# A change to a kernel

A Trainium2 kernel in Tile. Each change is traced through the code before it is run; then its result is given, and at the end why.

## The kernel

This version passes the check below.

~~~python
import math
from contextlib import ExitStack
import concourse.bass as bass
import concourse.tile as tile
from concourse import mybir
from concourse._compat import with_exitstack
from concourse.masks import make_identity
F32 = mybir.dt.float32
FR = mybir.dt.float32r
BF = mybir.dt.bfloat16
I32 = mybir.dt.int32
AF = mybir.ActivationFunctionType
ALU = mybir.AluOpType
AX = mybir.AxisListType
P = 128
EPS = 1e-5
EXP_LN = "natural_log_exp_and_others"
ROUND = 12582912.0
TWO_PI = 2.0 * math.pi
HALF_DOWN = 0.49999997
MOE_ACT = (1, 3, 5, 7)
QKV_ACT = (1, 3, 5, 7)
XP_BUFS, PART_BUFS, HS_BUFS, DA_BUFS = 2, 3, 3, 3
WAVE, PHASE, BQ, BK, BV, BCONV, DSKIP, ALOG, NCOLS = 0, 1, 2, 3, 4, 5, 7, 9, 41
BO, BOUT, GATES, WAVER, BDT, KCONV, NROWS = 0, 128, 256, 272, 400, 656, 1680
@with_exitstack
def macaron_kernel(
    ctx: ExitStack,
    tc: tile.TileContext,
    x_in: bass.AP,
    gate_w: bass.AP,
    expert_w: bass.AP,
    wqkvo: bass.AP,
    proj_w: bass.AP,
    o_w: bass.AP,
    sim_w: bass.AP,
    in_w: bass.AP,
    x_w: bass.AP,
    dt_w: bass.AP,
    out_w: bass.AP,
    cols_in: bass.AP,
    rows_in: bass.AP,
    out: bass.AP,
):
    nc = tc.nc
    B, S, C = x_in.shape
    J = S // P
    NE0 = gate_w.shape[1]
    NE1 = sim_w.shape[1]
    HD1 = 64
    W3 = 3 * HD1
    NH = 2
    NS = 16
    DTR = 64
    const = ctx.enter_context(tc.tile_pool(name="const", bufs=1))
    small = ctx.enter_context(tc.tile_pool(name="small", bufs=3))
    lnp = ctx.enter_context(tc.tile_pool(name="lnp", bufs=2))
    dram = ctx.enter_context(tc.tile_pool(name="dram", bufs=2, space=bass.MemoryType.DRAM))
    f32 = lambda ap: ap.bitcast(F32)
    last = [None]
    def chain(i):
        if last[0] is not None:
            tc.add_manual_dep(
                i.ins,
                last[0],
                mybir.DependencyInfo(mybir.DependencyClass.NoSync, mybir.DependencyReason.DATA),
                reason="table order",
            )
        last[0] = i.ins.name
    def act(*args, **kwargs):
        chain(nc.scalar.activation(*args, **kwargs))
    def keep_exp_ln():
        chain(nc.scalar.preload_act_table_set(EXP_LN))
    def weave(parts):
        steps = []
        for i, (start, end, n, gen) in enumerate(parts):
            steps += [(start + (end - start) * k / n, i, gen) for k in range(n)]
        for _, _, gen in sorted(steps, key=lambda v: v[:2]):
            next(gen)
        for _, _, _, gen in parts:
            assert next(gen, None) is None
    xs = [const.tile([P, J, C], F32, tag=f"x{b}", name=f"x{b}") for b in range(B)]
    def load_x(b):
        nc.sync.dma_start(xs[b], x_in[b].rearrange("(j p) c -> p j c", p=P))
    def load(pool, name, src, tag=None):
        t = pool.tile(list(src.shape), F32, tag=tag or name, name=name)
        nc.sync.dma_start(t, src)
        return t
    load_x(0)
    gw = load(const, "gw", gate_w)
    keep_exp_ln()
    ident = const.tile([P, P], F32, tag="ident", name="ident")
    make_identity(nc, ident)
    ident_bf = const.tile([P, P], BF, tag="ident_bf", name="ident_bf")
    nc.vector.tensor_copy(ident_bf, ident)
    ones = const.tile([P, P], F32, tag="ones", name="ones")
    nc.gpsimd.memset(ones, 1.0)
    half_pi = const.tile([P, 1], F32, tag="half_pi", name="half_pi")
    nc.gpsimd.memset(half_pi, math.pi / 2)
    mask = const.tile([P, P], BF, tag="mask", name="mask")
    nc.gpsimd.memset(mask, 0.0)
    nc.gpsimd.affine_select(
        out=mask, in_=mask, compare_op=ALU.is_ge, fill=-1e30, base=0, pattern=[[-1, P]], channel_multiplier=1
    )
    rank_i = const.tile([P, J, NE1], I32, tag="rank_i", name="rank_i")
    nc.gpsimd.iota(rank_i, pattern=[[0, J], [-1, NE1]], base=NE1, channel_multiplier=0)
    rank = const.tile([P, J, NE1], F32, tag="rank", name="rank")
    nc.vector.tensor_copy(rank, rank_i)
    def split_into(hi, lo, src):
        nc.scalar.copy(hi, src)
        nc.vector.tensor_sub(lo, src, f32(hi))
    def parts_of(pool, shape, name):
        return [pool.tile(shape, FR, tag=f"{name}_{i}", name=f"{name}_{i}") for i in ("hi", "lo")]
    def split(pool, src, name):
        both = parts_of(pool, list(src.shape), name)
        split_into(*both, src)
        return both
    def product3(out, lhs, rhs, first=True, final=True):
        for k, (a, b) in enumerate(((0, 0), (0, 1), (1, 0))):
            nc.tensor.matmul(out, lhsT=lhs[a], rhs=rhs[b], start=first and k == 0, stop=final and k == 2)
    def rsqrt(v, name, up=0):
        y = small.tile([P, J], F32, tag="rs_y", name=f"y_{name}")
        a = small.tile([P, J], F32, tag="rs_a", name=f"a_{name}")
        act(a, v, AF.Ln, scale=float(2.0 ** (2 * up)))
        act(y, a, AF.Exp, scale=-0.5)
        if up:
            nc.vector.tensor_scalar_mul(y, y, float(2.0**up))
        n = small.tile([P, J], F32, tag="rs_n", name=f"n_{name}")
        nc.vector.tensor_mul(n, v, y)
        nc.vector.tensor_mul(n, n, y)
        nc.vector.tensor_scalar(n, n, -0.5, 1.5, ALU.mult, ALU.add)
        nc.vector.tensor_mul(y, y, n)
        return y
    def layernorm_t(b, name, pt, whole=False, dest=None, lo_engine=None):
        x = xs[b]
        st = small.tile([P, J, 6], F32, tag="ln_st", name=f"st_{name}")
        mv = small.tile([P, J, 2], F32, tag="ln_mv", name=f"mv_{name}")
        for j in range(J):
            nc.vector.bn_stats(st[:, j, :], x[:, j, :])
        for j in range(J):
            nc.vector.bn_aggr(mv[:, j, :], st[:, j, :])
        ve = small.tile([P, J], F32, tag="ln_ve", name=f"ve_{name}")
        nc.vector.tensor_scalar_add(ve, mv[:, :, 1], EPS)
        rstd = rsqrt(ve, f"ln_{name}")
        off = small.tile([P, J], F32, tag="ln_off", name=f"off_{name}")
        nc.vector.scalar_tensor_tensor(off, mv[:, :, 0], -1.0, rstd, ALU.mult, ALU.mult)
        xn = lnp.tile([P, J, C], F32, tag="xn", name=f"xn_{name}", bufs=1)
        for j in range(J):
            nc.scalar.activation(
                xn[:, j, :], x[:, j, :], AF.Identity, bias=off[:, j : j + 1], scale=rstd[:, j : j + 1]
            )
            nc.tensor.transpose(pt[:, j * P : (j + 1) * P], xn[:, j, :], ident)
        if dest is None:
            dest = [lnp.tile([P, S], FR, tag=f"x{i}", name=f"x{i}_{name}", bufs=XP_BUFS) for i in "hl"]
        nc.scalar.copy(dest[0], pt)
        xnT = None
        if whole:
            xnT = lnp.tile([P, S], F32, tag="xnT", name=f"xnT_{name}", bufs=1)
            nc.scalar.copy(xnT, pt)
            nc.gpsimd.tensor_sub(dest[1], xnT, f32(dest[0]))
        else:
            nc.vector.tensor_sub(dest[1], pt, f32(dest[0]))
        return dest, xnT, mv, rstd
    def tok(parts, j):
        return [t[:, j * P : (j + 1) * P] for t in parts]
    def bc(v, n):
        return v.unsqueeze(2).to_broadcast([P, J, n])
    def first_max(lg, n, name):
        m = small.tile([P, J], F32, tag=f"{name[:2]}m", name=f"m_{name}")
        nc.vector.tensor_reduce(m, lg, AX.X, ALU.max)
        oh = small.tile([P, J, n], F32, tag=f"{name[:2]}oh{n}", name=f"oh_{name}")
        nc.vector.tensor_tensor(oh, lg, bc(m, n), ALU.is_equal)
        rk = rank[:, :, NE1 - n :]
        nc.vector.tensor_mul(oh, oh, rk)
        r = small.tile([P, J], F32, tag="top_r", name=f"r_{name}")
        nc.vector.tensor_reduce(r, oh, AX.X, ALU.max)
        nc.vector.tensor_tensor(oh, rk, bc(r, n), ALU.is_equal)
        return m, oh
    def top2(lg, n, name):
        m1, oh1 = first_max(lg, n, f"t1{name}")
        rest = small.tile([P, J, n], F32, tag=f"rest{n}", name=f"rest_{name}")
        nc.vector.scalar_tensor_tensor(rest, oh1, -1e30, lg, ALU.mult, ALU.add)
        m2, oh2 = first_max(rest, n, f"t2{name}")
        return m1, oh1, m2, oh2
    MOE_STEPS = 3 + 2 * J
    def moe(pool, psum, b, name):
        x = xs[b]
        xp, xnT, _, _ = layernorm_t(b, name, psum("tr", [P, S], f"ptx_{name}"), whole=True)
        yield
        pl = psum("tr", [P, J, NE0], f"pl_{name}")
        for j in range(J):
            nc.tensor.matmul(pl[:, j, :], lhsT=xnT[:, j * P : (j + 1) * P], rhs=gw, start=True, stop=True)
        lg = small.tile([P, J, NE0], F32, tag="lg0", name=f"lg_{name}")
        nc.scalar.copy(lg, pl)
        m1, oh1, m2, oh2 = top2(lg, NE0, name)
        e = small.tile([P, J], F32, tag="moe_e", name=f"e_{name}")
        nc.vector.tensor_sub(e, m2, m1)
        act(e, e, AF.Exp)
        r = small.tile([P, J], F32, tag="moe_r", name=f"r_{name}")
        nc.vector.tensor_scalar(r, e, 1.0, 2.0, ALU.add, ALU.mult)
        nc.vector.reciprocal(r, r)
        nc.vector.tensor_mul(e, e, r)
        nc.vector.tensor_mul(oh1, oh1, bc(r, NE0))
        nc.vector.tensor_mul(oh2, oh2, bc(e, NE0))
        w = small.tile([P, J, NE0], F32, tag="moe_w", name=f"w_{name}")
        nc.vector.tensor_add(w, oh1, oh2)
        yield
        sums = {}
        half = NE0 // 2
        for h in range(2):
            for j in range(J):
                pe = psum("mm", [P, half, C], f"pe_{name}_{j}_{h}")
                product3(
                    pe.rearrange("p e c -> p (e c)"), tok(xp, j), [t[:, h * 512 : (h + 1) * 512] for t in ew]
                )
                for i in range(half):
                    k = h * half + i
                    if k in MOE_ACT:
                        if k not in sums:
                            sums[k] = pool.tile(
                                [P, J, C], F32, tag="my" if sums else "my0", name=f"my_{name}_{k}", bufs=4 if sums else 2
                            )
                        nc.scalar.activation(sums[k][:, j, :], pe[:, i, :], AF.Copy, scale=w[:, j, k : k + 1])
                    else:
                        nc.vector.scalar_tensor_tensor(
                            x[:, j, :], pe[:, i, :], w[:, j, k : k + 1], x[:, j, :], ALU.mult, ALU.add
                        )
                yield
            for k in MOE_ACT[1:]:
                if k // half == h:
                    nc.gpsimd.tensor_add(sums[MOE_ACT[0]], sums[MOE_ACT[0]], sums[k])
        nc.gpsimd.tensor_add(x, x, sums[MOE_ACT[0]])
        yield
    PHASE_STEPS = 5 + 2 * J
    def phase_attention(pool, psum, b):
        xp, xnT, _, _ = layernorm_t(b, f"pa{b}", psum("tr", [P, S], f"ptx_pa{b}"), whole=True)
        yield
        angles = []
        for i in range(2):
            pq = psum("mm", [P, S], f"pq_{b}_{i}")
            product3(pq, [t[:, i, :] for t in wqk], xp)
            turn = pool.tile([P, S], F32, tag="turn", name=f"turn_{b}_{i}")
            nc.scalar.activation(turn, pq, AF.Identity, bias=shift[:, i : i + 1])
            n = pool.tile([P, S], F32, tag="whole", name=f"n_{b}_{i}", bufs=1)
            nc.vector.tensor_scalar(n, turn, ROUND, ROUND, ALU.add, ALU.subtract)
            f = pool.tile([P, S], F32, tag="frac", name=f"f_{b}_{i}")
            nc.vector.tensor_sub(f, turn, n)
            nc.gpsimd.tensor_scalar(f, f, HALF_DOWN, -HALF_DOWN, ALU.min, ALU.max)
            a = pool.tile([P, S], F32, tag="absf", name=f"a_{b}_{i}")
            nc.scalar.activation(a, f, AF.Abs)
            angles.append((f, a))
            yield
        po = psum("mm", [P, J, C], f"po_{b}")
        for j in range(J):
            nc.tensor.matmul(po[:, j, :], lhsT=xnT[:, j * P : (j + 1) * P], rhs=wvo, start=True, stop=True)
        vo = pool.tile([P, J, C + 1], F32, tag="vo", name=f"vo_{b}")
        nc.vector.tensor_add(vo[:, :, :C], po, bvo.unsqueeze(1).to_broadcast([P, J, C]))
        nc.gpsimd.memset(vo[:, :, C : C + 1], 1.0)
        yield
        hi = pool.tile([P, 4, S], FR, tag="trig_hi", name=f"trig_hi_{b}")
        lo = pool.tile([P, 4, S], FR, tag="trig_lo", name=f"trig_lo_{b}")
        for i, (f, a) in enumerate(angles):
            for k, (src, kw) in enumerate(((f, dict(scale=TWO_PI)), (a, dict(scale=-TWO_PI, bias=half_pi)))):
                t = pool.tile([P, S], F32, tag="trig", name=f"trig_{b}_{i}_{k}")
                act(t, src, AF.Sin, **kw)
                nc.scalar.copy(hi[:, 2 * i + k, :], t)
                nc.gpsimd.tensor_sub(lo[:, 2 * i + k, :], t, f32(hi[:, 2 * i + k, :]))
        keep_exp_ln()
        yield
        eT = pool.tile([P, J, S], F32, tag="eT", name=f"eT_{b}")
        for j in range(J):
            pc = psum("mm", [P, S], f"pc_{b}_{j}")
            for i in range(2):
                product3(
                    pc,
                    [t[:, 2 + i, j * P : (j + 1) * P] for t in (hi, lo)],
                    [t[:, i, :] for t in (hi, lo)],
                    first=i == 0,
                    final=i == 1,
                )
            act(eT[:, j, :], pc, AF.Exp, scale=1.0 / math.sqrt(P))
            yield
        for q in range(J):
            pz = psum("acc", [P, C + 1], f"pz_{b}_{q}")
            for j in range(J):
                nc.tensor.matmul(
                    pz, lhsT=eT[:, j, q * P : (q + 1) * P], rhs=vo[:, j, :], start=j == 0, stop=j == J - 1
                )
            r = small.tile([P, 1], F32, tag="pa_r", name=f"par_{b}_{q}")
            nc.vector.reciprocal(r, pz[:, C : C + 1])
            nc.vector.scalar_tensor_tensor(xs[b][:, q, :], pz[:, :C], r, xs[b][:, q, :], ALU.mult, ALU.add)
            yield
    GATE_STEPS = 3
    QKV_STEPS = NE1 // 2 * 2 + 1
    ATT_STEPS = 1 + 2 * J + NE1 // 2 + 1
    def expert_gates(pool, psum, b, name, held):
        xp, xnT, mv, rstd = layernorm_t(b, name, psum("tr", [P, S], f"ptx_{name}"), whole=True)
        ss = small.tile([P, J], F32, tag="ea_ss", name=f"ss_{name}")
        nc.vector.tensor_mul(ss, rstd, rstd)
        nc.vector.tensor_mul(ss, ss, mv[:, :, 1])
        nc.vector.tensor_scalar(ss, ss, float(C), 1e-24, ALU.mult, ALU.max)
        rn = rsqrt(ss, f"ea_{name}", up=20)
        yield
        pl = psum("tr", [P, J, NE1], f"pl_{name}")
        for j in range(J):
            nc.tensor.matmul(pl[:, j, :], lhsT=xnT[:, j * P : (j + 1) * P], rhs=simn, start=True, stop=True)
        lg = small.tile([P, J, NE1], F32, tag="lg1", name=f"lg_{name}")
        nc.vector.tensor_mul(lg, pl, bc(rn, NE1))
        nc.vector.tensor_sub(lg, lg, sg.unsqueeze(1).to_broadcast([P, J, NE1]))
        m1, oh1, _, oh2 = top2(lg, NE1, name)
        gm = small.tile([P, J], F32, tag="gm", name=f"gm_{name}")
        nc.vector.tensor_scalar_max(gm, m1, 0.0)
        off = small.tile([P, J], F32, tag="off", name=f"off_{name}")
        nc.vector.tensor_scalar(off, m1, 0.0, None, ALU.is_le)
        nc.vector.tensor_add(oh1, oh1, oh2)
        nc.vector.tensor_mul(oh1, oh1, bc(off, NE1))
        on = small.tile([P, J, NE1], F32, tag="on", name=f"on_{name}")
        nc.vector.scalar_tensor_tensor(on, lg, 0.0, oh1, ALU.is_gt, ALU.add)
        rw = small.tile([P, J, NE1], F32, tag="rw", name=f"rw_{name}")
        nc.vector.scalar_tensor_tensor(rw, lg, 0.0, bc(gm, NE1), ALU.max, ALU.subtract)
        act(rw, rw, AF.Exp)
        nc.vector.tensor_mul(rw, rw, on)
        rs = small.tile([P, J], F32, tag="rs", name=f"rs_{name}")
        nc.vector.tensor_reduce(rs, rw, AX.X, ALU.add)
        nc.vector.reciprocal(rs, rs)
        nc.vector.tensor_mul(rw, rw, bc(rs, NE1))
        yield
        rw2 = pool.tile([P, J, P], F32, tag="rw2", name=f"rw2_{name}", bufs=1)
        nc.gpsimd.memset(rw2, 0.0)
        nc.vector.tensor_copy(rw2[:, :, :NE1].bitcast(FR), rw)
        nc.vector.tensor_sub(rw2[:, :, NE1 : 2 * NE1], rw, rw2[:, :, :NE1])
        prw = psum("tr", [P, S], f"prw_{name}")
        for j in range(J):
            nc.tensor.transpose(prw[:, j * P : (j + 1) * P], rw2[:, j, :], ident)
        rwT = pool.tile([P, S], FR, tag="rwT", name=f"rwT_{name}")
        nc.scalar.copy(rwT, prw)
        held[name] = xp, rw, rwT
        yield
    def expert_qkv(pool, psum, b, name, held):
        xp, rw, rwT = held[name]
        qkv = pool.tile([P, J, W3], F32, tag="qkv", name=f"qkv_{name}")
        sums = None
        for h in range(NE1 // 2):
            parts = None
            for j in range(J):
                pp = psum("mm", [P, 2, W3], f"pp_{name}_{j}_{h}")
                product3(
                    pp.rearrange("p e w -> p (e w)"),
                    tok(xp, j),
                    [t[:, h * 2 * W3 : (h + 1) * 2 * W3] for t in pw],
                )
                if h in QKV_ACT:
                    if parts is None:
                        parts = [
                            pool.tile([P, J, W3], F32, tag="part", name=f"part_{name}_{h}_{i}", bufs=PART_BUFS)
                            for i in range(2)
                        ]
                    for i in range(2):
                        k = 2 * h + i
                        nc.scalar.activation(parts[i][:, j, :], pp[:, i, :], AF.Copy, scale=rw[:, j, k : k + 1])
                else:
                    for i in range(2):
                        k = 2 * h + i
                        if k == 0:
                            nc.vector.tensor_scalar_mul(qkv[:, j, :], pp[:, i, :], rw[:, j, k : k + 1])
                        else:
                            nc.vector.scalar_tensor_tensor(
                                qkv[:, j, :], pp[:, i, :], rw[:, j, k : k + 1], qkv[:, j, :], ALU.mult, ALU.add
                            )
                if j == 1:
                    yield
            if parts is not None:
                if sums is None:
                    sums = pool.tile([P, J, W3], F32, tag="sums", name=f"sums_{name}", bufs=1)
                    nc.gpsimd.tensor_add(sums, parts[0], parts[1])
                else:
                    nc.gpsimd.tensor_add(sums, sums, parts[0])
                    nc.gpsimd.tensor_add(sums, sums, parts[1])
            yield
        vv = pool.tile([P, J, 2, HD1], F32, tag="vv", name=f"vv_{name}", bufs=1)
        nc.gpsimd.tensor_add(
            vv,
            qkv[:, :, 2 * HD1 :].unsqueeze(2).to_broadcast([P, J, 2, HD1]),
            sums[:, :, 2 * HD1 :].unsqueeze(2).to_broadcast([P, J, 2, HD1]),
        )
        nc.gpsimd.tensor_add(qkv[:, :, : 2 * HD1], qkv[:, :, : 2 * HD1], sums[:, :, : 2 * HD1])
        held[name] = qkv, vv, rwT
        yield
    def expert_attend(pool, psum, b, name, held, store):
        x = xs[b]
        qkv, vv, rwT = held.pop(name)
        qkT = pool.tile([HD1, 2, S], F32, tag="qkT", name=f"qkT_{name}", bufs=1)
        for i in range(2):
            pt = psum("tr", [HD1, S], f"pqk_{name}_{i}")
            for j in range(J):
                nc.tensor.transpose(pt[:, j * P : (j + 1) * P], qkv[:, j, i * HD1 : (i + 1) * HD1], ident)
            nc.scalar.activation(qkT[:, i, :], pt, AF.Copy, scale=1.0 if i else 1.0 / math.sqrt(HD1))
        yield
        den = small.tile([P, J], F32, tag="den", name=f"den_{name}")
        pat = psum("acc", [P, S], f"pat_{name}")
        for q in range(J):
            n = (q + 1) * P
            psc = psum("mm", [P, S], f"psc_{name}_{q}")
            nc.tensor.matmul(psc[:, :n], lhsT=qkT[:, 0, q * P : n], rhs=qkT[:, 1, :n], start=True, stop=False)
            nc.tensor.matmul(psc[:, q * P : n], lhsT=ident_bf, rhs=mask, start=False, stop=True)
            nm = small.tile([P, 1], F32, tag="nm", name=f"nm_{name}_{q}")
            nc.vector.tensor_reduce(nm, psc[:, :n], AX.X, ALU.max, negate=True)
            s = pool.tile([P, S], F32, tag="s", name=f"s_{name}_{q}")
            act(s[:, :n], psc[:, :n], AF.Exp, bias=nm, accum_out=den[:, q : q + 1])
            yield
            ptr = psum("tr", [P, S], f"ptr_{name}_{q}")
            for k in range(q + 1):
                nc.tensor.transpose(ptr[:, k * P : (k + 1) * P], s[:, k * P : (k + 1) * P], ident)
            sT = pool.tile([P, S], F32, tag="sT", name=f"sT_{name}_{q}")
            nc.scalar.copy(sT[:, :n], ptr[:, :n])
            for k in range(q + 1):
                nc.tensor.matmul(
                    pat[:, q * P : n],
                    lhsT=vv[:, k].rearrange("p i d -> p (i d)"),
                    rhs=sT[:, k * P : (k + 1) * P],
                    start=k == 0,
                    stop=k == q,
                )
            yield
        atT = pool.tile([P, S], F32, tag="atT", name=f"atT_{name}", bufs=1)
        nc.scalar.copy(atT, pat)
        nc.vector.tensor_scalar_mul(den, den, 2.0)
        nc.vector.reciprocal(den, den)
        po = psum("acc", [P, J, C], f"po_{name}")
        for m in range(NE1 // 2):
            pm = psum("mm", [P, S], f"pm_{name}_{m}")
            nc.tensor.matmul(pm, lhsT=sel[:, m, :], rhs=rwT, start=True, stop=True)
            mixed = pool.tile([P, S], F32, tag="mixed", name=f"mixed_{name}_{m}", bufs=3)
            nc.vector.tensor_mul(mixed, pm, atT)
            for j in range(J):
                nc.tensor.matmul(
                    po[:, j, :],
                    lhsT=mixed[:, j * P : (j + 1) * P],
                    rhs=ow[:, m, :],
                    start=(m, j) == (0, 0),
                    stop=(m, j) == (NE1 // 2 - 1, J - 1),
                    skip_group_check=True,
                )
            yield
        for j in range(J):
            nc.vector.scalar_tensor_tensor(
                x[:, j, :], po[:, j, :], den[:, j : j + 1], x[:, j, :], ALU.mult, ALU.add
            )
        if store:
            nc.sync.dma_start(out[b].rearrange("(j p) c -> p j c", p=P), x)
        yield
    PRE_STEPS = 9
    SCAN_STEPS = NS * NH
    POST_STEPS = 3
    def scan_prepare(pool, psum, b, held):
        xpad = [pool.tile([P, S + 4], FR, tag=f"xpad{i}", name=f"xpad{i}_{b}", bufs=1) for i in range(2)]
        for t in xpad:
            nc.gpsimd.memset(f32(t)[:, 0:1], 0.0)
            nc.gpsimd.memset(f32(t)[:, S + 1 :], 0.0)
        layernorm_t(b, f"ss{b}", psum("tr", [P, S], f"ptx_ss{b}"), dest=[t[:, 1 : S + 1] for t in xpad])
        xp = [t[:, 1 : S + 1] for t in xpad]
        yield
        u = pool.tile([P, NH, S], F32, tag="u", name=f"u_{b}")
        for h in range(NH):
            px = psum("mm", [P, S], f"px_{b}_{h}")
            for k in range(4):
                product3(
                    px,
                    [t[:, k, h * P : (h + 1) * P] for t in wconv],
                    [t[:, k : k + S] for t in xpad],
                    first=k == 0,
                    final=k == 3,
                )
            nc.scalar.activation(u[:, h, :], px, AF.Identity, bias=cols[:, BCONV + h : BCONV + h + 1])
            yield
        z = pool.tile([P, J, NH * P], F32, tag="z", name=f"z_{b}")
        for i in range(2):
            pz = psum("mm", [P, 2, NH * P], f"pres_{b}_{i}")
            for k in range(2):
                product3(pz[:, k, :], tok(xp, 2 * i + k), wres)
            nc.scalar.copy(z[:, 2 * i : 2 * i + 2, :], pz)
            yield
        pbc = psum("mm", [P, S], f"pbc_{b}")
        product3(pbc, [t[:, P:] for t in wx], xp)
        br = pool.tile([P, S], FR, tag="br", name=f"br_{b}")
        nc.scalar.copy(br, pbc)
        nc.vector.tensor_sub(br[32 : 32 + NS], pbc[32 : 32 + NS], f32(br[32 : 32 + NS]))
        cr = pool.tile([P, S], F32, tag="cr", name=f"cr_{b}", bufs=1)
        nc.scalar.copy(cr[64 : 64 + NS], pbc[64 : 64 + NS])
        cd = dram.tile([NS, S], F32, tag="cd", name=f"cd_{b}")
        nc.sync.dma_start(cd, cr[64 : 64 + NS])
        pd = psum("mm", [P, S], f"pd_{b}")
        product3(pd, [t[:, :P] for t in wx], xp)
        dr = pool.tile([P, S], FR, tag="cr", name=f"dr_{b}", bufs=1)
        nc.scalar.copy(dr, pd)
        nc.vector.tensor_sub(dr[DTR:], pd[DTR:], f32(dr[DTR:]))
        yield
        act(u, u, AF.Silu)
        act(z, z, AF.Silu)
        keep_exp_ln()
        yield
        dl = pool.tile([P, NH, S], F32, tag="dl", name=f"dl_{b}")
        du = pool.tile([P, NH, S], F32, tag="du", name=f"du_{b}")
        held[b] = u, z, dl, du, br, cd
        for h in range(NH):
            pz = psum("mm", [P, S], f"pdt_{b}_{h}")
            cs = slice(h * P, (h + 1) * P)
            nc.tensor.matmul(pz, lhsT=wdt[0][:, cs], rhs=dr, start=True, stop=False)
            nc.tensor.matmul(pz, lhsT=wdt[1][:DTR, cs], rhs=dr[:DTR], start=False, stop=False)
            nc.tensor.matmul(pz, lhsT=bdt[:, cs], rhs=ones2[:, 0:1].to_broadcast([2, S]), start=False, stop=True)
            e = pool.tile([P, S], F32, tag="sp_e", name=f"spe_{b}_{h}", bufs=1)
            w = pool.tile([P, S], F32, tag="sp_w", name=f"spw_{b}_{h}", bufs=1)
            nc.scalar.activation(e, pz, AF.Abs)
            act(e, e, AF.Exp, scale=-1.0)
            nc.scalar.activation(w, e, AF.Identity, bias=ones[:, 0:1])
            nc.vector.scalar_tensor_tensor(e, w, -1.0, e, ALU.add, ALU.subtract)
            act(w, w, AF.Ln)
            nc.vector.scalar_tensor_tensor(w, pz, 0.0, w, ALU.max, ALU.add)
            nc.gpsimd.tensor_sub(dl[:, h, :], w, e)
            nc.gpsimd.tensor_mul(du[:, h, :], dl[:, h, :], u[:, h, :])
            yield
    def scan_states(pool, psum, b, held):
        u, z, dl, du, br, cd = held[b]
        ys = [psum("ys", [P, 2, NH * P], f"ys_{b}_{i}") for i in range(2)]
        held[b] = u, z, ys
        for n in range(NS):
            cn = pool.tile([P, S], F32, tag="cn", name=f"cn_{b}_{n}", bufs=3)
            nc.sync.dma_start(cn, cd[n : n + 1, :].to_broadcast([P, S]))
            hs = pool.tile([P, NH, S], F32, tag="hs", name=f"hs_{b}_{n}", bufs=HS_BUFS)
            for h in range(NH):
                db = psum("d", [P, S], f"db_{b}_{n}_{h}")
                nc.tensor.matmul(
                    db, lhsT=eyeb[:, n : n + 1].to_broadcast([P, P]), rhs=br, start=True, stop=True
                )
                da = pool.tile([P, S], F32, tag="da", name=f"da_{b}_{n}_{h}", bufs=DA_BUFS)
                act(da, dl[:, h, :], AF.Exp, scale=a_neg[:, h * NS + n : h * NS + n + 1])
                nc.vector.tensor_mul(db, db, du[:, h, :])
                nc.vector.tensor_tensor_scan(hs[:, h, :], da, db, 0.0, ALU.mult, ALU.add)
                if h == 0:
                    yield
            nc.gpsimd.tensor_mul(hs, hs, cn.unsqueeze(1).to_broadcast([P, NH, S]))
            for j in range(J):
                for h in range(NH):
                    nc.tensor.matmul(
                        ys[j // 2][:, j % 2, h * P : (h + 1) * P],
                        lhsT=hs[:, h, j * P : (j + 1) * P],
                        rhs=ident,
                        is_transpose=True,
                        start=(n, j % 2, h) == (0, 0, 0),
                        stop=False,
                        skip_group_check=True,
                    )
            yield
    def scan_finish(pool, psum, b, held):
        u, z, ys = held.pop(b)
        for j in range(J):
            for h in range(NH):
                nc.tensor.matmul(
                    ys[j // 2][:, j % 2, h * P : (h + 1) * P],
                    lhsT=u[:, h, j * P : (j + 1) * P],
                    rhs=dskip[:, h, :],
                    start=False,
                    stop=(j % 2, h) == (1, 1),
                    skip_group_check=True,
                )
        for i in range(2):
            nc.vector.tensor_mul(z[:, 2 * i : 2 * i + 2, :], ys[i], z[:, 2 * i : 2 * i + 2, :])
        yield
        yzT = u
        for h in range(NH):
            pt = psum("tr", [P, S], f"pyz_{b}_{h}")
            for j in range(J):
                nc.tensor.transpose(pt[:, j * P : (j + 1) * P], z[:, j, h * P : (h + 1) * P], ident)
            nc.scalar.copy(yzT[:, h, :], pt)
        yield
        po = psum("acc", [P, J, C], f"pso_{b}")
        nc.tensor.matmul(
            po, lhsT=ones2, rhs=bout.unsqueeze(1).to_broadcast([2, J, C]), start=True, stop=False, skip_group_check=True
        )
        for j in range(J):
            for h in range(NH):
                nc.tensor.matmul(
                    po[:, j, :],
                    lhsT=yzT[:, h, j * P : (j + 1) * P],
                    rhs=wout[:, h, :],
                    start=False,
                    stop=(j, h) == (J - 1, NH - 1),
                    skip_group_check=True,
                )
        nc.vector.tensor_add(xs[b], po, xs[b])
        yield
    cols = load(const, "cols", cols_in)
    const2 = ctx.enter_context(tc.tile_pool(name="const2", bufs=1))
    first = ExitStack()
    const1 = first.enter_context(tc.tile_pool(name="const1", bufs=1))
    ROWS1 = WAVER + P
    ps0 = tc.tile_pool(name="ps0", bufs=1, space=bass.MemoryType.PSUM)
    with tc.tile_pool(name="stage1", bufs=1) as stage, ps0 as pool0:
        ew = split(const1, load(stage, "ew", expert_w), "ew")
        for b in range(1, B):
            load_x(b)
        rows = stage.tile([P, ROWS1], F32, tag="rows", name="rows")
        nc.sync.dma_start(rows, rows_in[:, :ROWS1].to_broadcast([P, ROWS1]))
        wa = load(stage, "wa", wqkvo)
        simw = load(stage, "simw", sim_w)
        inv_row = stage.tile([P, P], F32, tag="inv_row", name="inv_row")
        nc.vector.tensor_scalar_add(inv_row, rows[:, WAVER : WAVER + P], 1e-8)
        nc.vector.reciprocal(inv_row, inv_row)
        nc.vector.tensor_scalar_mul(inv_row, inv_row, 1.0 / TWO_PI)
        wqk_raw = stage.tile([P, 2, P], F32, tag="wqk_raw", name="wqk_raw")
        nc.vector.tensor_mul(wqk_raw, wa[:, 0:2, :], inv_row.unsqueeze(1).to_broadcast([P, 2, P]))
        wqk = split(const1, wqk_raw, "wqk")
        inv_w = const.tile([P, 1], F32, tag="inv_w", name="inv_w")
        nc.vector.tensor_scalar_add(inv_w, cols[:, WAVE : WAVE + 1], 1e-8)
        nc.vector.reciprocal(inv_w, inv_w)
        shift = const.tile([P, 2], F32, tag="shift", name="shift")
        for i, c in enumerate((BQ, BK)):
            nc.vector.scalar_tensor_tensor(
                shift[:, i : i + 1], cols[:, c : c + 1], inv_w, cols[:, PHASE : PHASE + 1], ALU.mult, ALU.add
            )
        nc.vector.tensor_scalar_mul(shift, shift, 1.0 / TWO_PI)
        pvo = pool0.tile([P, 2, P], F32, tag="pvo", name="pvo")
        nc.tensor.matmul(pvo[:, 0, :], lhsT=wa[:, 2, :], rhs=wa[:, 3, :], start=True, stop=True)
        nc.tensor.matmul(
            pvo[:, 1, :], lhsT=cols[:, BV : BV + 1].to_broadcast([P, P]), rhs=wa[:, 3, :], start=True, stop=True
        )
        wvo = const1.tile([P, P], F32, tag="wvo", name="wvo")
        nc.vector.tensor_copy(wvo, pvo[:, 0, :])
        bvo = const1.tile([P, P], F32, tag="bvo", name="bvo")
        nc.vector.tensor_add(bvo, pvo[:, 1, :], rows[:, BO : BO + P])
        simn = const.tile([P, NE1], F32, tag="simn", name="simn")
        sq = small.tile([P, NE1], F32, tag="sq", name="sq")
        nc.vector.tensor_mul(sq, simw, simw)
        pn = pool0.tile([P, NE1], F32, tag="pn", name="pn")
        nc.tensor.matmul(pn, lhsT=ones, rhs=sq, start=True, stop=True)
        nrm = small.tile([P, NE1], F32, tag="nrm", name="nrm")
        act(nrm, pn, AF.Sqrt)
        nc.vector.tensor_scalar_max(nrm, nrm, 1e-12)
        nc.vector.reciprocal(nrm, nrm)
        nc.vector.tensor_mul(simn, simw, nrm)
        keep_exp_ln()
        sg = const.tile([P, NE1], F32, tag="sg", name="sg")
        act(sg, rows[:, GATES : GATES + NE1], AF.Exp, scale=-1.0)
        nc.vector.tensor_scalar_add(sg, sg, 1.0)
        nc.vector.reciprocal(sg, sg)
        a_neg = const.tile([P, NH * NS], F32, tag="a_neg", name="a_neg")
        act(a_neg, cols[:, ALOG : ALOG + NH * NS], AF.Exp)
        nc.vector.tensor_scalar_mul(a_neg, a_neg, -1.0)
        sel = const.tile([P, NE1 // 2, P], FR, tag="sel", name="sel")
        eye2 = stage.tile([P, NE1], F32, tag="eye2", name="eye2")
        nc.vector.tensor_add(eye2, ident[:, :NE1], ident[:, NE1 : 2 * NE1])
        nc.vector.tensor_copy(
            sel.rearrange("e m (i d) -> e (m i) d", i=2), eye2.unsqueeze(2).to_broadcast([P, NE1, HD1])
        )
        eyeb = const.tile([P, NS], FR, tag="eyeb", name="eyeb")
        nc.vector.tensor_add(eyeb, ident[:, :NS], ident[:, 32 : 32 + NS])
        dskip = const.tile([P, NH, P], F32, tag="dskip", name="dskip")
        for h in range(NH):
            nc.vector.tensor_scalar_mul(dskip[:, h, :], ident, cols[:, DSKIP + h : DSKIP + h + 1])
        ones2 = const.tile([2, P], FR, tag="ones2", name="ones2")
        nc.vector.tensor_copy(ones2, ones[:2])
    pw = parts_of(const2, [P, NE1 * W3], "pw")
    wconv = parts_of(const2, [P, 4, NH * P], "wconv")
    wres = parts_of(const2, [P, NH * P], "wres")
    wx = parts_of(const2, [P, 2 * P], "wx")
    wdt = parts_of(const2, [P, NH * P], "wdt")
    bdt = const2.tile([2, NH * P], FR, tag="bdt", name="bdt")
    bout = const2.tile([2, C], FR, tag="bout", name="bout")
    ow = const2.tile([P, NE1 // 2, C], F32, tag="ow", name="ow")
    wout = const2.tile([P, NH, C], F32, tag="wout", name="wout")
    WEIGHT_STEPS = 6 + 1 + 4 + 1
    def weights(stage):
        for i in range(6):
            cs = slice(i * 512, (i + 1) * 512)
            raw = load(stage, f"pw{i}", proj_w[:, cs], tag="pw")
            split_into(pw[0][:, cs], pw[1][:, cs], raw)
            yield
        nc.sync.dma_start(ow, o_w)
        nc.sync.dma_start(wout, out_w)
        win = load(stage, "win", in_w)
        split_into(*wres, win[:, NH * P :])
        yield
        for k in range(4):
            tap = stage.tile([P, NH * P], F32, tag="tap", name=f"tap{k}")
            c0 = KCONV + k * NH * P
            nc.sync.dma_start(tap, rows_in[:, c0 : c0 + NH * P].to_broadcast([P, NH * P]))
            nc.gpsimd.tensor_mul(tap, tap, win[:, : NH * P])
            split_into(wconv[0][:, k, :], wconv[1][:, k, :], tap)
            yield
        wx_raw = load(stage, "wx", x_w)
        wx2 = stage.tile([P, 2 * P], F32, tag="wx2", name="wx2")
        nc.gpsimd.memset(wx2, 0.0)
        for d0, s0, n in ((0, 0, DTR), (DTR, 0, DTR), (P, DTR, NS), (P + 32, DTR, NS), (P + 64, DTR + NS, NS)):
            nc.vector.tensor_copy(wx2[:, d0 : d0 + n], wx_raw[:, s0 : s0 + n])
        split_into(*wx, wx2)
        wdt_raw = stage.tile([P, NH * P], F32, tag="wdt", name="wdt")
        for i in range(2):
            nc.sync.dma_start(wdt_raw[i * DTR : (i + 1) * DTR, :], dt_w)
        split_into(*wdt, wdt_raw)
        row = stage.tile([1, NH * P + C], F32, tag="row", name="row")
        nc.sync.dma_start(row[:, : NH * P], rows_in[:, BDT : BDT + NH * P])
        nc.sync.dma_start(row[:, NH * P :], rows_in[:, BOUT : BOUT + C])
        hi = stage.tile([1, NH * P + C], F32, tag="row_hi", name="row_hi")
        nc.scalar.copy(hi.bitcast(FR), row)
        nc.vector.tensor_sub(row.bitcast(FR), row, hi)
        for dst, cs in ((bdt, slice(0, NH * P)), (bout, slice(NH * P, NH * P + C))):
            nc.sync.dma_start(f32(dst[0:1, :]), hi[:, cs])
            nc.sync.dma_start(f32(dst[1:2, :]), row[:, cs])
        yield
    def psum_of(pool, bufs):
        return lambda tag, shape, name: pool.tile(shape, F32, tag=tag, name=name, bufs=bufs[tag])
    with (
        tc.tile_pool(name="one", bufs=2) as pool,
        tc.tile_pool(name="stage2", bufs=1) as stage,
        tc.tile_pool(name="ps1", bufs=1, space=bass.MemoryType.PSUM) as pp,
    ):
        psum = psum_of(pp, dict(mm=4, tr=2, acc=2))
        parts = []
        for b in range(B):
            t = float(b)
            parts += [
                (t, t + 1, MOE_STEPS, moe(pool, psum, b, f"ma{b}")),
                (t + 1, t + 2.2, PHASE_STEPS, phase_attention(pool, psum, b)),
                (t + 2.2, t + 3.2, MOE_STEPS, moe(pool, psum, b, f"mb{b}")),
            ]
        parts.append((2.0, 7.0, WEIGHT_STEPS, weights(stage)))
        weave(parts)
    first.close()
    with (
        tc.tile_pool(name="two", bufs=2) as pool,
        tc.tile_pool(name="ps2", bufs=1, space=bass.MemoryType.PSUM) as pp,
    ):
        psum = psum_of(pp, dict(mm=2, tr=1, acc=1, d=2, ys=2))
        parts, held = [], {}
        def expert_parts(t, b, name, store):
            return [
                (t - 0.15, t, GATE_STEPS, expert_gates(pool, psum, b, name, held)),
                (t, t + 0.5, QKV_STEPS, expert_qkv(pool, psum, b, name, held)),
                (t + 0.5, t + 1, ATT_STEPS, expert_attend(pool, psum, b, name, held, store)),
            ]
        for b in range(B):
            t = float(b)
            parts += expert_parts(t, b, f"ea{b}", False)
            parts += [
                (t + 1, t + 1.25, PRE_STEPS, scan_prepare(pool, psum, b, held)),
                (t + 1.25, t + 2.25, SCAN_STEPS, scan_states(pool, psum, b, held)),
                (t + 2.25, t + 2.35, POST_STEPS, scan_finish(pool, psum, b, held)),
            ]
            parts += expert_parts(t + 2.5, b, f"eb{b}", True)
        weave(parts)
def _layouts(i):
    import numpy as np
    a = {k: np.asarray(v) for k, v in i.items()}
    halves = lambda v: v.reshape(2, 128, -1).transpose(1, 0, 2).reshape(128, -1)
    p = "L1_attn_"
    w = {c: a[f"L0_attn_W{c}"] for c in "qkvo"}
    return {
        "x_in": a["L0_attn_x"],
        "gate_w": a["L0_ffn_gate_w"].T,
        "expert_w": a["L0_ffn_expert_w"].transpose(2, 0, 1).reshape(128, -1),
        "wqkvo": np.stack([w["q"].T, w["k"].T, w["v"], w["o"].T], axis=1),
        "proj_w": np.concatenate([a[f"L1_ffn_{c}_proj"] for c in "qkv"], axis=2).transpose(1, 0, 2).reshape(128, -1),
        "o_w": a["L1_ffn_o_proj"].reshape(8, 128, 128).transpose(1, 0, 2),
        "sim_w": a["L1_ffn_sim_matrix"],
        "in_w": a[p + "W_in"],
        "x_w": a[p + "W_x"],
        "dt_w": a[p + "W_dt"],
        "out_w": a[p + "W_out"].reshape(2, 128, 128).transpose(1, 0, 2),
        "cols_in": np.concatenate(
            [a[f"L0_attn_{c}"].reshape(128, 1) for c in ("wavelengths", "phase_bias", "bq", "bk", "bv")]
            + [halves(a[p + c]) for c in ("b_conv", "D", "A_log")],
            axis=1,
        ),
        "rows_in": np.concatenate(
            [a["L0_attn_bo"], a[p + "b_out"], a["L1_ffn_gates"], a["L0_attn_wavelengths"], a[p + "b_dt"]]
            + [a[p + "K_conv"].reshape(-1)]
        ).reshape(1, -1),
    }
def kernel(**inputs):
    import numpy as np
    import concourse.bacc as bacc
    from concourse.bass_utils import run_bass_kernel_spmd
    nc = bacc.Bacc("TRN2", target_bir_lowering=False, num_devices=1)
    arrays, args = {}, []
    for name, v in _layouts(inputs).items():
        v = np.ascontiguousarray(v)
        arrays[f"{name}_dram"] = v
        args.append(
            nc.dram_tensor(f"{name}_dram", v.shape, mybir.dt.from_np(v.dtype), kind="ExternalInput").ap()
        )
    shape = inputs["L0_attn_x"].shape
    args.append(nc.dram_tensor("out_dram", shape, F32, kind="ExternalOutput").ap())
    with tile.TileContext(nc) as tc:
        macaron_kernel(tc, *args)
    return run_bass_kernel_spmd(nc, [arrays], core_ids=[0]).results[0]["out_dram"]
~~~

## The check

Each version is built for the chip and then run in the instruction-level simulator with its race detector on. The run must end, and the outputs must be finite and agree with the reference within bounds. A version can fail by a data race, a semaphore race, a deadlock, NaN or inf, wrong values, a read of memory that it has not written, or a refusal by the build. The simulator fills memory that was never written with NaN and refuses most reads of bytes that still belong to an earlier tile. Tile gives a tile its slot at its first write; tiles of one tag take their slots in the order in which the code first writes them, while other ready work may be reordered; a deadlock over slots is found when the kernel is built.

## Change 1, to the kernel above

~~~diff
--- before.py
+++ after.py
@@ -78,7 +78,8 @@
         for _, _, gen in sorted(steps, key=lambda v: v[:2]):
             next(gen)
         for _, _, _, gen in parts:
-            assert next(gen, None) is None
+            for _ in gen:
+                raise AssertionError("a step too many")
     xs = [const.tile([P, J, C], F32, tag=f"x{b}", name=f"x{b}") for b in range(B)]
     def load_x(b):
         nc.sync.dma_start(xs[b], x_in[b].rearrange("(j p) c -> p j c", p=P))
@@ -521,14 +522,14 @@
             yield
     def scan_states(pool, psum, b, held):
         u, z, dl, du, br, cd = held[b]
-        ys = [psum("ys", [P, 2, NH * P], f"ys_{b}_{i}") for i in range(2)]
+        ys = [psum("acc", [P, 2, NH * P], f"ys_{b}_{i}") for i in range(2)]
         held[b] = u, z, ys
         for n in range(NS):
             cn = pool.tile([P, S], F32, tag="cn", name=f"cn_{b}_{n}", bufs=3)
             nc.sync.dma_start(cn, cd[n : n + 1, :].to_broadcast([P, S]))
             hs = pool.tile([P, NH, S], F32, tag="hs", name=f"hs_{b}_{n}", bufs=HS_BUFS)
             for h in range(NH):
-                db = psum("d", [P, S], f"db_{b}_{n}_{h}")
+                db = psum("mm", [P, S], f"db_{b}_{n}_{h}")
                 nc.tensor.matmul(
                     db, lhsT=eyeb[:, n : n + 1].to_broadcast([P, P]), rhs=br, start=True, stop=True
                 )
@@ -573,7 +574,7 @@
                 nc.tensor.transpose(pt[:, j * P : (j + 1) * P], z[:, j, h * P : (h + 1) * P], ident)
             nc.scalar.copy(yzT[:, h, :], pt)
         yield
-        po = psum("acc", [P, J, C], f"pso_{b}")
+        po = psum("tr", [P, J, C], f"pso_{b}")
         nc.tensor.matmul(
             po, lhsT=ones2, rhs=bout.unsqueeze(1).to_broadcast([2, J, C]), start=True, stop=False, skip_group_check=True
         )
@@ -589,6 +590,25 @@
                 )
         nc.vector.tensor_add(xs[b], po, xs[b])
         yield
+    MOE_T, PHASE_T, EXPERT_T, SCAN_T = 8.0, 12.0, 32.0, 44.0
+    def moe_parts(pool, psum, t, b, name):
+        gen = moe(pool, psum, b, name)
+        return [(t - MOE_T, t, 2, gen), (t, t + MOE_T, MOE_STEPS - 2, gen)]
+    def phase_parts(pool, psum, t, b):
+        gen = phase_attention(pool, psum, b)
+        return [(t - PHASE_T, t, 5, gen), (t, t + PHASE_T, PHASE_STEPS - 5, gen)]
+    def expert_parts(pool, psum, t, b, name, held, store):
+        return [
+            (t - 0.3 * EXPERT_T, t, GATE_STEPS, expert_gates(pool, psum, b, name, held)),
+            (t, t + EXPERT_T, QKV_STEPS, expert_qkv(pool, psum, b, name, held)),
+            (t + EXPERT_T, t + 2 * EXPERT_T, ATT_STEPS, expert_attend(pool, psum, b, name, held, store)),
+        ]
+    def scan_parts(pool, psum, t, b, held):
+        return [
+            (t - 0.6 * SCAN_T, t - 0.1 * SCAN_T, PRE_STEPS, scan_prepare(pool, psum, b, held)),
+            (t, t + SCAN_T, SCAN_STEPS, scan_states(pool, psum, b, held)),
+            (t + SCAN_T, t + 1.1 * SCAN_T, POST_STEPS, scan_finish(pool, psum, b, held)),
+        ]
     cols = load(const, "cols", cols_in)
     const2 = ctx.enter_context(tc.tile_pool(name="const2", bufs=1))
     first = ExitStack()
@@ -707,46 +727,33 @@
             nc.sync.dma_start(f32(dst[0:1, :]), hi[:, cs])
             nc.sync.dma_start(f32(dst[1:2, :]), row[:, cs])
         yield
-    def psum_of(pool, bufs):
-        return lambda tag, shape, name: pool.tile(shape, F32, tag=tag, name=name, bufs=bufs[tag])
-    with (
-        tc.tile_pool(name="one", bufs=2) as pool,
-        tc.tile_pool(name="stage2", bufs=1) as stage,
-        tc.tile_pool(name="ps1", bufs=1, space=bass.MemoryType.PSUM) as pp,
-    ):
-        psum = psum_of(pp, dict(mm=4, tr=2, acc=2))
-        parts = []
+    psp = ctx.enter_context(tc.tile_pool(name="ps", bufs=1, space=bass.MemoryType.PSUM))
+    PSUM_BUFS = dict(mm=4, tr=2, acc=2)
+    def psum(tag, shape, name):
+        return psp.tile(shape, F32, tag=tag, name=name, bufs=PSUM_BUFS[tag])
+    with tc.tile_pool(name="one", bufs=2) as pool, tc.tile_pool(name="stage2", bufs=1) as stage:
+        parts, t = [], 0.0
         for b in range(B):
-            t = float(b)
-            parts += [
-                (t, t + 1, MOE_STEPS, moe(pool, psum, b, f"ma{b}")),
-                (t + 1, t + 2.2, PHASE_STEPS, phase_attention(pool, psum, b)),
-                (t + 2.2, t + 3.2, MOE_STEPS, moe(pool, psum, b, f"mb{b}")),
-            ]
-        parts.append((2.0, 7.0, WEIGHT_STEPS, weights(stage)))
+            parts += moe_parts(pool, psum, t + b * MOE_T, b, f"ma{b}")
+        t += B * MOE_T
+        parts.append((t, t + 4 * PHASE_T, WEIGHT_STEPS, weights(stage)))
+        for b in range(B):
+            parts += phase_parts(pool, psum, t + b * PHASE_T, b)
+        t += B * PHASE_T
+        for b in range(B):
+            parts += moe_parts(pool, psum, t + b * MOE_T, b, f"mb{b}")
         weave(parts)
     first.close()
-    with (
-        tc.tile_pool(name="two", bufs=2) as pool,
-        tc.tile_pool(name="ps2", bufs=1, space=bass.MemoryType.PSUM) as pp,
-    ):
-        psum = psum_of(pp, dict(mm=2, tr=1, acc=1, d=2, ys=2))
-        parts, held = [], {}
-        def expert_parts(t, b, name, store):
-            return [
-                (t - 0.15, t, GATE_STEPS, expert_gates(pool, psum, b, name, held)),
-                (t, t + 0.5, QKV_STEPS, expert_qkv(pool, psum, b, name, held)),
-                (t + 0.5, t + 1, ATT_STEPS, expert_attend(pool, psum, b, name, held, store)),
-            ]
+    with tc.tile_pool(name="two", bufs=2) as pool:
+        parts, held, t = [], {}, 0.0
         for b in range(B):
-            t = float(b)
-            parts += expert_parts(t, b, f"ea{b}", False)
-            parts += [
-                (t + 1, t + 1.25, PRE_STEPS, scan_prepare(pool, psum, b, held)),
-                (t + 1.25, t + 2.25, SCAN_STEPS, scan_states(pool, psum, b, held)),
-                (t + 2.25, t + 2.35, POST_STEPS, scan_finish(pool, psum, b, held)),
-            ]
-            parts += expert_parts(t + 2.5, b, f"eb{b}", True)
+            parts += expert_parts(pool, psum, t + b * EXPERT_T, b, f"ea{b}", held, False)
+        t += (B + 0.5) * EXPERT_T
+        for b in range(B):
+            parts += scan_parts(pool, psum, t + b * SCAN_T, b, held)
+        t += B * SCAN_T
+        for b in range(B):
+            parts += expert_parts(pool, psum, t + b * EXPERT_T, b, f"eb{b}", held, True)
         weave(parts)
 def _layouts(i):
     import numpy as np
@@ -790,6 +797,6 @@
         )
     shape = inputs["L0_attn_x"].shape
     args.append(nc.dram_tensor("out_dram", shape, F32, kind="ExternalOutput").ap())
-    with tile.TileContext(nc) as tc:
+    with tile.TileContext(nc, schedule_with_timeline_sim=True) as tc:
         macaron_kernel(tc, *args)
     return run_bass_kernel_spmd(nc, [arrays], core_ids=[0]).results[0]["out_dram"]
~~~

### Trace

1. The diff, in order.
 - `weave`: the tail check becomes a `for _ in gen` that raises.
 - `scan_states`: `ys` moves from PSUM tag "ys" to "acc"; `db` from "d" to "mm".
 - `scan_finish`: `po` moves from "acc" to "tr".
 - New helpers `moe_parts`, `phase_parts`, `expert_parts`, `scan_parts` set the times.
 - One PSUM pool `ps` with mm=4, tr=2, acc=2 replaces `ps1` and `ps2`.
 - Both weaves run batches stage by stage instead of batch by batch.
 - `TileContext` gets `schedule_with_timeline_sim=True`.

2. Tail check. `moe_parts` lists one `gen` twice, with 2 and `MOE_STEPS - 2` entries; `phase_parts` with 5 and `PHASE_STEPS - 5`. The sums are the yield counts, so each generator is suspended at its last yield and the loop only finishes it. A second loop over a finished generator yields nothing. Closed.

3. PSUM space. `z` is built from two halves of two j, so J=4 and S=512; [P, S] and [P, 2, 256] in fp32 are both 2048 bytes, one bank. 4+2+2 = 8 banks. The Trainium skill's PSUM page gives 8 banks of 2 KiB per partition. `[P, C+1]` for `pz` takes one bank as well. It fits.

4. First weave. Do shared buffers cross? `xnT` has one slot. With starts 8 apart, batch b's `moe` runs step 0 at t-8 and step 1, which last reads `xnT`, at t-4; the next batch's step 0 is at t. For the phases, the first layernorm is at 8B-12, level with the last `moe`'s step 1, and the earlier list index puts that read first. `acc` here holds only `pz`, written and read within one step. Nothing crosses there.

5. Second weave, times. Proj columns are 6*512 = 3072 = NE1*192, so NE1=16 and ATT_STEPS = 1+8+8+1 = 18. The last `ea` batch starts at (B-1)*32, so its attend runs from 32B to 32B+32. Scan starts use `t += (B + 0.5) * EXPERT_T`, so `scan_states` of batch 0 begins at 32B+16. These overlap. Let T = 32B+16. Attend step k lies at T + (k-9)*1.778; states step k at T + k*44/32 = T + 1.375k.

6. Order on "acc" there. `pat` is first written at attend step 2 and last read by `nc.scalar.copy(atT, pat)` in step 9, at T. That same step writes `po` with m=0. The tie at T goes to attend, whose list index is lower. States step 0 only calls `psum("acc", ...)` for the two `ys`, which takes no slot. Step 1, at T+1.375, holds the transposes writing `ys[0]` (j=0,1) and `ys[1]` (j=2,3). So first writes run pat, po, ys0, ys1 over two slots. `ys0` takes `pat`'s slot. `ys1` needs `po`'s slot, which is freed only after the `scalar_tensor_tensor` reads of `po` in attend step 17, at T+14.2.

7. Is that only a delay? Tile may run later ready work, and attend steps 10 to 17 do not read `ys`. They need `pm` in "mm", whose four slots are now shared with `db`. Does that supply continue while `ys1` waits? `hs` has HS_BUFS = 3. `hs_0` is read by the transposes into `ys[1]`, so its slot stays held. `hs_1` and `hs_2` are held the same way. `hs_3` is first written by `tensor_tensor_scan` at n=3, and that scan cannot start. The scan is also a reader of `db_3_0`, so `db_3_0` keeps its "mm" slot.

8. "mm" first writes near the end, by time after T:
 - `db_3_0`: states step 6, 8.25
 - `pm_5`: attend step 14, 8.89
 - `db_3_1`: step 7, 9.625
 - `pm_6`: step 15, 10.67
 - `db_4_0`: step 8, 11.0
 - `db_4_1`: step 9, 12.375
 - `pm_7`: attend step 16, 12.444
 The dbs of n=0..2 drain, since their hs slots were free and their da tiles are read by those scans. `pm_5` and `pm_6` drain through `mixed` into the held `po`. After that `db_3_0`, `db_3_1`, `db_4_0` and `db_4_1` each hold a slot. The matmul into `db` needs only `eyeb` and `br`, so nothing delays its first write. Should it be delayed, `pm_7` would still stand behind it, because first writes of one tag keep code order.

9. Closing the loop: `pm_7` waits for one of four dbs; `db_3_0` for the scan into `hs_3`; `hs_3` for `hs_0`'s transposes into `ys1`; `ys1` for `po`'s release; `po` for the m=7 matmuls, which read `mixed` from `pm_7`. That is a cycle. Could `da` shorten it? DA_BUFS = 3 lets `da_3_0`, `da_3_1`, `da_4_0` in and then blocks; that adds waits and frees nothing. B drops out of these offsets, so the batch count does not matter here.

10. Remaining places. Between successive scans, `scan_finish` of b starts at the same time as `scan_states` of b+1 and has the lower index. Its first step contains the last reads of both `ys`, before the next `ys` are written a step later. That handover closes. The first `eb` attend, 32 after the last states end, finds "acc" free. `held[b]` is set in prepare step 7, which starts before t - 4.4, ahead of the states' read. `po` on "tr" in `scan_finish` is a normal one-bank accumulator, written and read in one step. `scan_prepare(0)` starts at 32B-10.4, after `ea0` ends at 64 when B is 3 or more; B is not printed.

11. Weighing. The new sharing of "acc" between `po` of the last `ea` batch and both `ys` demands three live tiles from two slots, and the "mm" sharing blocks the way out one `pm` short. The cycle follows from tag order alone, whichever scheduling mode picks among ready work. It would arise while the kernel is built, before values are computed. The forecast is a deadlock over slots.

Verdict before the run: it deadlocks (chance of passing: 6 in 100).

### Result

The version deadlocked.

~~~text
DeadlockException: Deadlock detected!
Tile rw2_eb1_12493 (needed by I-12494, InstMemset from kernel.py::330) is waiting for a slot of tag 'rw2' of pool 'two' (bufs=1); all of that tag's slots are held by rw2_eb0_12121.
Tile mv_ss4_9599 (needed by I-9604, InstBNStatsAggregate from kernel.py::142) is waiting for a slot of tag 'ln_mv' of pool 'small' (bufs=3); all of that tag's slots are held by mv_ss1_7928, mv_ss2_8485, mv_ss3_9042.
Tile xpad1_2_8478 (needed by I-8481, InstMemset from kernel.py::459) is waiting for a slot of tag 'xpad1' of pool 'two' (bufs=1); all of that tag's slots are held by xpad1_1_7921.
Tile xpad0_2_8477 (needed by I-8479, InstMemset from kernel.py::459) is waiting for a slot of tag 'xpad0' of pool 'two' (bufs=1); all of that tag's slots are held by xpad0_1_7920.
Tile ys_0_1_7706 (needed by I-7727, InstMatmult from kernel.py::545) is waiting for a slot of tag 'acc' of pool 'ps' (bufs=2); all of that tag's slots are held by po_ea7_7696, ys_0_0_7705.
Tile da_0_4_1_7862 (needed by I-7863, InstActivation from kernel.py::71) is waiting for a slot of tag 'da' of pool 'two' (bufs=3); all of that tag's slots are held by da_0_3_0_7816, da_0_3_1_7830, da_0_4_0_7856.
Tile hs_0_3_7813 (needed by I-7819, InstTensorScalarPtr from kernel.py::539) is waiting for a slot of tag 'hs' of pool 'two' (bufs=3); all of that tag's slots are held by hs_0_0_7709, hs_0_1_7741, hs_0_2_7781.
Tile cn_0_6_7911 (needed by I-7912, InstDMACopy from kernel.py::529) is waiting for a slot of tag 'cn' of pool 'two' (bufs=3); all of that tag's slots are held by cn_0_3_7811, cn_0_4_7851, cn_0_5_7883.
Tile pm_ea7_7_7875 (needed by I-7876, InstMatmult from kernel.py::433) is waiting for a slot of tag 'mm' of pool 'ps' (bufs=4); all of that tag's slots are held by db_0_3_0_7814, db_0_3_1_7828, db_0_4_0_7854, db_0_4_1_7860.
If the tiles on a line above must be live at the same time, raise bufs= for their tag or give some of them another tag.
[cut]
~~~

## Trying a fix

Steps 6 to 9 found this cycle: `ys_0_1` waits on `po_ea7`, `hs_0_3` on `hs_0_0`, and `pm_ea7_7` behind `db_0_3_0` to `db_0_4_1`. The start in step 5 sets it off, so `scan_states` must begin after the last `ea` attend.

~~~diff
--- before.py
+++ after.py
@@ -749,5 +749,5 @@
         for b in range(B):
             parts += expert_parts(pool, psum, t + b * EXPERT_T, b, f"ea{b}", held, False)
-        t += (B + 0.5) * EXPERT_T
+        t += (B + 1) * EXPERT_T
         for b in range(B):
             parts += scan_parts(pool, psum, t + b * SCAN_T, b, held)
~~~

The last attend ends its reads of `po` at 32B+30.2; `ys` is now first written at 32B+33.4, and every `pm` precedes every `db`. In code order "acc" then holds at most two live tiles and "mm" stays within four. `scan_prepare(0)` still overlaps the attend, but its PSUM tiles live within one step. `rwT` is the tightest count: its old tile is last read 0.36 before a third is written. No space total changes. A numeric or race fault hidden so far remains the risk. Chance of passing: 88 in 100.

The patched version passed the check.

The pass confirms that the later start removes the deadlock; the patched version was not run on a chip. The try's "must" is stricter than the cause: by the trace's reckoning a start at 32B+21 would already put `pm_ea7_7`, at 32B+28.4, ahead of `db_0_3_0`, at 32B+29.25, though that was not run. It cures the fault and gives up the overlap of the first `scan_states` with the last `ea` attend, though not that of `scan_prepare`. The forecast's "every `pm` precedes every `db`" is true of the `ea` attends; the `pm` of the `eb` attends come after the scans. Its "`rwT` is the tightest count" holds for the second weave alone, since in the first a third pair of split `x` tiles comes before the last read of an old pair.

## Why change 1 failed

The rule, from the stated behaviour of Tile: tiles of one tag get slots in code order of first write, so no later tile of that tag, however ready, can pass one that waits. Before the change `ys` had two slots of its own tag and `db` two of tag "d", so `scan_states` took no slot that the attend's `po` or `pm` needed.

On a chip. The build stops while the instructions are being ordered, so no program exists and nothing reaches a chip.

The trace in hindsight. The verdict was right, and steps 6 to 9 decided it.

Step 10 left B open; the message's `ea7` suggests eight batches, with scan preparation of batch 0 at 245.6 in the failing version and 261.6 in the patched version, both after `ea0` ends at 64.

Step 4's "Nothing crosses there" is too broad: it leaves out the split `x` tiles of `layernorm_t`, which have `XP_BUFS` = 2. With eight batches, the first phase's pair comes at 52, while the `moe` of batch 6 has products to make until 54.2 and batch 7 holds the other pair. That is only a wait: those products come before the first `pq`, at 54.4.

To carry over. When tiles of two woven generators are moved onto shared tags, list the first writes of each tag in weave order through the overlap, and check that a tile held for long can still get every tile that its release needs.
